# A change to a kernel

A Trainium2 kernel in Tile for eight cores. Each change is traced through the code before it is run; then its result is given, and at the end why.

## The inputs

From the reference program:

~~~python
kernel_name = 'mk_sandwich_d1_jaxref_r8_5c4851'
_drawn_inputs = setup_float32
def setup_float32(seed: int=0):
    np.random.seed(seed)
    _w = jnp.asarray
    def _L0_attn_setup():
        import jax, jax.numpy as jnp
        import numpy as np
        B, L, IN_DIM = (4, 256, 128)
        H, D = (16, 64)
        OUT_DIM = 128
        key = jax.random.key(0)
        k1, k2, k3 = jax.random.split(key, 3)
        inputs = jax.random.normal(k1, (B, L, IN_DIM), dtype=jnp.float32)
        W_qkv = jax.random.normal(k2, (IN_DIM, 3 * H * D), dtype=jnp.float32) * IN_DIM ** (-0.5)
        W_out = jax.random.normal(k3, (H * D, OUT_DIM), dtype=jnp.float32) * (H * D) ** (-0.5)
        return {'inputs': inputs, 'W_qkv': W_qkv, 'W_out': W_out}
    _L0_attn_in = _L0_attn_setup()
    def _L0_ffn_setup():
        import jax, jax.numpy as jnp
        import numpy as np
        D_MODEL = 128
        D_FF = 512
        N_EXPERTS = 8
        INIT_SCALE = 0.1
        def _trunc_normal(key, shape, std):
            return std * jax.random.truncated_normal(key, -2.0, 2.0, shape, dtype=jnp.float32)
        key = jax.random.key(0)
        ks = jax.random.split(key, 5)
        x = jax.random.normal(ks[0], (4, 128, D_MODEL), dtype=jnp.float32)
        router_W = _trunc_normal(ks[1], (D_MODEL, N_EXPERTS), INIT_SCALE / np.sqrt(D_MODEL))
        router_b = jnp.zeros((N_EXPERTS,), dtype=jnp.float32)
        W1 = _trunc_normal(ks[2], (N_EXPERTS, D_MODEL, D_FF), INIT_SCALE / np.sqrt(D_MODEL))
        b1 = jnp.zeros((N_EXPERTS, D_FF), dtype=jnp.float32)
        W2 = _trunc_normal(ks[3], (N_EXPERTS, D_FF, D_MODEL), INIT_SCALE / np.sqrt(D_FF))
        b2 = jnp.zeros((N_EXPERTS, D_MODEL), dtype=jnp.float32)
        return {'x': x, 'router_W': router_W, 'router_b': router_b, 'W1': W1, 'b1': b1, 'W2': W2, 'b2': b2}
    _L0_ffn_in = _L0_ffn_setup()
    _d = {'L0_attn_inputs': _L0_attn_in['inputs'], 'L0_attn_W_qkv': _L0_attn_in['W_qkv'], 'L0_attn_W_out': _L0_attn_in['W_out'], 'L0_ffn_router_W': _L0_ffn_in['router_W'], 'L0_ffn_router_b': _L0_ffn_in['router_b'], 'L0_ffn_W1': _L0_ffn_in['W1'], 'L0_ffn_b1': _L0_ffn_in['b1'], 'L0_ffn_W2': _L0_ffn_in['W2'], 'L0_ffn_b2': _L0_ffn_in['b2']}
    _x0 = _d['L0_attn_inputs']
    _d['L0_attn_inputs'] = jax.random.normal(jax.random.fold_in(jax.random.key(0), 1), (2, 1024, 128), dtype=_x0.dtype)
    del _x0
    return _d
def setup_float32(seed=0):
    import zlib
    import numpy as np
    out = dict(_drawn_inputs(seed))
    spreads = {'L0_ffn_router_b': (0.0, 0.1), 'L0_ffn_b1': (0.0, 0.1), 'L0_ffn_b2': (0.0, 0.1)}
    factors = {}
    for name, (base, spread) in spreads.items():
        noise = np.random.default_rng([zlib.crc32(name.encode()), seed]).standard_normal(out[name].shape)
        drawn = base * np.exp(spread * noise) if base else spread * noise
        out[name] = jnp.asarray(drawn.astype(out[name].dtype))
    for name, factor in factors.items():
        out[name] = (out[name] * factor).astype(out[name].dtype)
    return out
def setup_inputs():
    return {k: jnp.asarray(v).astype(jnp.bfloat16) for k, v in setup_float32(0).items()}
~~~

## The kernel

This version passes the check below.

~~~python
from contextlib import ExitStack
from concourse import mybir
import concourse.bass as bass
from concourse.masks import make_identity
F32 = mybir.dt.float32
F16 = mybir.dt.float16
BF = mybir.dt.bfloat16
U32 = mybir.dt.uint32
AF = mybir.ActivationFunctionType
ALU = mybir.AluOpType
GROUPS = [list(range(8))]
BANK = 2048
BOUND = (72 / 16) ** 2
def input_shard_spec():
    return {"L0_attn_inputs": (None, ("core_a", "core_b", "hbm"), None)}
def kernel(tc, ins, outs):
    nc = tc.nc
    x = ins["L0_attn_inputs"]
    wqkv = ins["L0_attn_W_qkv"]
    wout = ins["L0_attn_W_out"]
    rw = ins["L0_ffn_router_W"]
    rb = ins["L0_ffn_router_b"]
    w1 = ins["L0_ffn_W1"]
    b1 = ins["L0_ffn_b1"]
    w2 = ins["L0_ffn_W2"]
    b2 = ins["L0_ffn_b2"]
    out = outs[0]
    with ExitStack() as es:
        cst = es.enter_context(tc.sbuf_pool(name="cst", bufs=1))
        wk = es.enter_context(tc.sbuf_pool(name="wk", bufs=2))
        pP = es.enter_context(tc.sbuf_pool(name="pP", bufs=7))
        ps = es.enter_context(tc.psum_pool(name="ps", bufs=1))
        turn = {"S": 0, "M": 0, "z": 0}
        places = {"S": (0, 2), "M": (6, 7), "z": (0, 1, 2), "O": (4,)}
        def psum(kind, shape, dtype, name):
            n = turn.get(kind, 0)
            turn[kind] = n + 1
            spots = places[kind]
            return ps.tile(shape, dtype, name=f"{name}_{n}", offset=BANK * spots[n % len(spots)])
        xs = cst.tile([128, 2, 128], BF, name="xs")
        nc.sync.dma_start(out=xs[:], in_=x[:, :, :].rearrange("b p d -> p b d"))
        wq = cst.tile([128, 3, 128], BF, name="wq")
        pid = nc.scalar.partition_id()
        nc.scalar.dma_start(
            out=wq[:],
            in_=wqkv[:, :].rearrange("d (t c) -> d t c", t=3)[:, :, bass.ds(pid * 128, 128)],
        )
        nc.scalar.preload_act_table_set("natural_log_exp_and_others")
        eps = cst.tile([128, 1], F32, name="eps")
        nc.vector.memset(eps[:], 1e-5)
        warm = cst.tile([128, 512], F16, name="warm")
        nc.vector.memset(warm[:], 0.0)
        idle = ps.tile([128, 512], F32, name="idle", offset=BANK * 3)
        def keep_warm(n, idle=idle):
            for _ in range(n):
                nc.tensor.matmul(idle[:], lhsT=warm[:, 0:128], rhs=warm[:], start=True, stop=True)
        ident = cst.tile([128, 128], F16, name="ident")
        make_identity(nc, ident[:])
        identf = cst.tile([128, 128], F32, name="identf")
        make_identity(nc, identf[:])
        V = cst.tile([128, 16, 2, 65], F16, name="V")
        nc.gpsimd.memset(V[:, :, :, 64:65], 1.0)
        iota8 = cst.tile([128, 8], F32, name="iota8")
        nc.gpsimd.iota(iota8[:], pattern=[[1, 8]], base=0, channel_multiplier=0, allow_small_or_imprecise_dtypes=True)
        def ln_of(var, tag, scale=1.0, bias=None):
            lnv = wk.tile([128, 1], F32, name="lnv" + tag)
            nc.scalar.activation(lnv[:], var, AF.Ln, scale=scale, bias=eps[:] if bias is None else bias)
            return lnv
        def rstd_of(lnv, tag):
            r = wk.tile([128, 1], F32, name="r" + tag)
            nc.scalar.activation(r[:], lnv[:], AF.Exp, scale=-0.5)
            return r
        def stats(src, tag, pool=None):
            st = wk.tile([128, 6], F32, name="st" + tag)
            mv = (pool or wk).tile([128, 2], F32, name="mv" + tag)
            nc.vector.bn_stats(st[:], src)
            nc.vector.bn_aggr(mv[:], st[:])
            return mv
        XT = [cst.tile([128, 8, 128], F16, name=f"XT{b}") for b in range(2)]
        OT = [cst.tile([128, 8, 128], F16, name=f"OT{b}") for b in range(2)]
        ORx = [cst.tile([128, 8, 128], F16, name=f"OR{b}") for b in range(2)]
        OUTB = [cst.tile([128, 128], BF, name=f"OUTB{b}") for b in range(2)]
        PARTS = (((0, 128),), ((0, 64), (64, 128)))
        OUTG = [[cst.tile([(hi - lo) // 2, 8, 2, 128], BF, name=f"OUTG{b}{lo}") for lo, hi in PARTS[b]] for b in range(2)]
        bad = cst.tile([1, 1], F32, name="bad")
        FLG = cst.tile([1, 8, 1], F32, name="FLG")
        mesh = es.enter_context(ExitStack())
        cc = mesh.enter_context(tc.collective(
            replica_groups=GROUPS,
            shared_outs=[t[:] for t in XT + ORx + OUTG[0] + OUTG[1] + [FLG]], sems=8))
        def send(k, dst, src, **pat):
            cc = link[0]
            inc = cc.remote_dma_broadcast_einops(dst[:], src, remote_sem=cc.sems[k], **pat)
            cc.wait_inc(cc.sems[k], inc, acquire=[dst[:]])
        link = [cc]
        ET = mybir.EngineType
        order = es.enter_context(ExitStack())
        order.enter_context(tc.manual_schedule(engines={ET.PE, ET.Activation, ET.DVE}))
        st6 = [wk.tile([128, 6], F32, name=f"stx{b}") for b in range(2)]
        mvx = [cst.tile([128, 2], F32, name=f"mvx{b}") for b in range(2)]
        for b in range(2):
            nc.vector.bn_stats(st6[b][:], xs[:, b, :])
        for b in range(2):
            nc.vector.bn_aggr(mvx[b][:], st6[b][:])
        lnv = [cst.tile([128, 1], F32, name=f"lnx{b}") for b in range(2)]
        rx = [cst.tile([128, 1], F32, name=f"rx{b}") for b in range(2)]
        for b in range(2):
            nc.scalar.activation(lnv[b][:], mvx[b][:, 1:2], AF.Ln, bias=eps[:])
        for b in range(2):
            nc.scalar.activation(rx[b][:], lnv[b][:], AF.Exp, scale=-0.5)
        keep_warm(8)
        xn = []
        for b in range(2):
            t = cst.tile([128, 128], F16, name=f"xn{b}")
            nc.vector.tensor_scalar(t[:], xs[:, b, :], mvx[b][:, 0:1], rx[b][:], ALU.subtract, ALU.mult)
            xn.append(t)
        gram = ps.tile([128, 2, 64], F32, name="gram", offset=BANK * 4)
        grams = cst.tile([128, 2, 64], BF, name="grams")
        for b in range(2):
            pt = psum("M", [128, 128], F16, "pt")
            nc.tensor.transpose(pt[:], xn[b][:], ident[:])
            t = cst.tile([128, 128], F16, name=f"xnT{b}")
            nc.vector.tensor_copy(t[:], pt[:])
            send(b, XT[b], t[:], repeat="R p c -> S p R c")
            if b == 0:
                for t in range(2):
                    for h in range(2):
                        w = wq[:, t, 64 * h:64 * h + 64]
                        nc.tensor.matmul(gram[64 * h:64 * h + 64, t, :], lhsT=w, rhs=w, start=True, stop=True)
                nc.scalar.copy(grams[:], gram[:])
        prod = ps.tile([128, 64], F32, name="prod", offset=BANK * 5)
        for h in range(2):
            hs = slice(64 * h, 64 * h + 64)
            nc.tensor.matmul(prod[hs, :], lhsT=grams[hs, 0, :], rhs=grams[hs, 1, :], start=True, stop=True)
        keep_warm(3)
        rows = cst.tile([128, 1], F32, name="rows")
        ok = cst.tile([128, 1], F32, name="ok")
        def bound():
            nc.vector.tensor_reduce(rows[:], prod[:], mybir.AxisListType.X, ALU.add, apply_absolute_value=True)
            nc.vector.tensor_scalar(ok[:], rows[:], BOUND, None, ALU.is_le)
        xf32 = []
        xc32 = []
        vxe = []
        for b in range(2):
            t = cst.tile([128, 128], F32, name=f"xf32_{b}")
            nc.gpsimd.tensor_copy(t[:], xs[:, b, :])
            xf32.append(t)
            t = cst.tile([128, 128], F32, name=f"xc32_{b}")
            nc.gpsimd.tensor_scalar(t[:], xs[:, b, :], mvx[b][:, 0:1], None, ALU.subtract)
            xc32.append(t)
            t = cst.tile([128, 1], F32, name=f"vxe{b}")
            nc.gpsimd.tensor_scalar(t[:], mvx[b][:, 1:2], 1e-5, None, ALU.add)
            vxe.append(t)
        wo = cst.tile([128, 8, 128], BF, name="wo")
        w1s = cst.tile([128, 8, 128, 4], BF, name="w1s")
        w2s = cst.tile([128, 8, 4, 128], BF, name="w2s")
        b2r = cst.tile([128, 128], BF, name="b2r")
        sel = cst.tile([128, 8, 128], BF, name="sel")
        w1z = cst.tile([128, 8, 128, 4], BF, name="w1z")
        rwz = cst.tile([128, 8], BF, name="rwz")
        rbs = cst.tile([1, 8], BF, name="rbs")
        XF = [cst.tile([128, 128], F32, name=f"XF{b}") for b in range(2)]
        for b in range(2):
            nc.gpsimd.memset(XF[b][:, 0:1], 1.0)
        nc.gpsimd.memset(b2r[:], 0.0)
        nc.gpsimd.memset(sel[:], 1.0)
        nc.gpsimd.affine_select(out=sel[:], in_=sel[:], pattern=[[-1, 8], [0, 128]], compare_op=ALU.is_equal, fill=0.0, base=0, channel_multiplier=1)
        rwb = cst.tile([128, 8], BF, name="rwb")
        rwf = cst.tile([128, 8], F32, name="rwf")
        def load_weights():
            gate = cst.tile([1, 1], F16, name="gate")
            g = nc.sync.dma_start(out=gate[:], in_=XT[1][0:1, 0, 0:1])
            loads = [
                (wo[:], wout[:, :].rearrange("(r p) n -> p r n", p=128)),
                (rwb[:, :], rw[:, :]),
                (rbs[:, :], rb[:].unsqueeze(0)),
                (rwz[:, :], rw[0:1, :].to_broadcast([128, 8])),
                (b2r[0:8, :], b2[:, :]),
            ]
            for e in range(0, 8, 4):
                loads.append((w1s[:, e:e + 4, :, :], w1[e:e + 4, :, :].rearrange("e d (p c) -> d e p c", c=4)))
                loads.append((w1z[:, e:e + 4, :, :].rearrange("d e p c -> d e (p c)"), w1[e:e + 4, 0, :].unsqueeze(0).to_broadcast([128, 4, 512])))
            for e in range(0, 8, 4):
                loads.append((w2s[:, e:e + 4, :, :], w2[e:e + 4, :, :].rearrange("e (p c) n -> p e c n", c=4)))
            with tc.issue_after(g.ins):
                for dst, src in loads:
                    nc.sync.dma_start(out=dst, in_=src)
        def less_row0(*experts):
            for e in experts:
                nc.vector.tensor_tensor(w1s[:, e, :, :], w1s[:, e, :, :], w1z[:, e, :, :], ALU.subtract)
            lo, n = experts[0], len(experts)
            nc.sync.dma_start(out=w1s[0:1, lo:lo + n, :, :], in_=b1[lo:lo + n, :].rearrange("e (p c) -> e p c", c=4).unsqueeze(0))
        def router_weight():
            nc.vector.tensor_tensor(rwf[:], rwb[:], rwz[:], ALU.subtract)
            nc.vector.tensor_copy(rwf[0:1, :], rbs[:])
        KT = [[cst.tile([128, 512], F16, name=f"KT{b}{c}") for c in range(2)] for b in range(2)]
        QT = [[cst.tile([128, 512], F16, name=f"QT{b}{c}") for c in range(2)] for b in range(2)]
        def proj(b, c, t):
            xc = XT[b][:, 4 * c:4 * c + 4, :].rearrange("p r c -> p (r c)")
            pm = psum("M", [128, 512], F32, "pm")
            nc.tensor.matmul(pm[:], lhsT=wq[:, t, :], rhs=xc, start=True, stop=True)
            if t:
                nc.vector.tensor_scalar(KT[b][c][:], pm[:], ok[:], None, ALU.mult)
            else:
                nc.vector.tensor_copy(QT[b][c][:], pm[:])
        def proj_first():
            xc = XT[0][:, 0:4, :].rearrange("p r c -> p (r c)")
            for bank, t, lo, hi, eng in ((6, 1, 0, 128, 0), (4, 0, 0, 256, 1), (5, 0, 256, 512, 0), (7, 1, 128, 512, 1)):
                pm = ps.tile([128, 512], F32, name=f"pf{bank}", offset=BANK * bank)
                nc.tensor.matmul(pm[:, 0:hi - lo], lhsT=wq[:, t, :], rhs=xc[:, lo:hi], start=True, stop=True)
                dst = (QT, KT)[t][0][0][:, lo:hi]
                if t and eng:
                    nc.scalar.activation(dst, pm[:, 0:hi - lo], AF.Copy, scale=ok[:])
                elif t:
                    nc.vector.tensor_scalar(dst, pm[:, 0:hi - lo], ok[:], None, ALU.mult)
                elif eng:
                    nc.scalar.copy(dst, pm[:, 0:hi - lo])
                else:
                    nc.vector.tensor_copy(dst, pm[:, 0:hi - lo])
        def projv(b, c):
            pm = psum("M", [128, 4, 128], F32, "pm")
            for t in range(4):
                nc.tensor.matmul(pm[:, t, :], lhsT=XT[b][:, 4 * c + t, :], rhs=wq[:, 2, :], start=True, stop=True)
            blk = 8 * b + 4 * c
            nc.vector.tensor_copy(V[:, blk:blk + 4, :, 0:64], pm[:].rearrange("p t (h e) -> p t h e", h=2))
        steps = []
        for b in range(2):
            for c in range(2):
                js = list(range(4 * c + 4))
                packs = [[(j, 128 * max(0, j - 4 * c))] for j in js[:-2]] + [[(js[-2], 0), (js[-1], 256)]]
                if (b, c) == (1, 1):
                    packs = [packs[i] for i in (0, 4, 5, 6, 1, 2, 3)]
                for i, pk in enumerate(packs):
                    steps.append((b, c, pk, i == 0, i == len(packs) - 1))
        RC = cst.tile([128, 4, 2, 4], F32, name="RC")
        Pt = {}
        otile = {}
        def scores(k):
            b, c, pk, first, last = steps[k]
            s = psum("S", [128, 2, 512], F32, "s")
            for j, col in pk:
                n = 512 - 128 * max(0, j - 4 * c)
                for h in range(2):
                    nc.tensor.matmul(
                        s[:, h, col:col + n],
                        lhsT=KT[b][j // 4][64 * h:64 * h + 64, 128 * (j % 4):128 * (j % 4) + 128],
                        rhs=QT[b][c][64 * h:64 * h + 64, 512 - n:512],
                        start=True, stop=True)
            lo = pk[0][1]
            hi = pk[-1][1] + 512 - 128 * max(0, pk[-1][0] - 4 * c)
            P = pP.tile([128, 2, 512], F16, name="P", tag="P")
            nc.scalar.activation(P[:, :, lo:hi], s[:, :, lo:hi], AF.Exp, scale=0.125)
            for j, col in pk:
                if j >= 4 * c:
                    dg = P[:, :, col:col + 128]
                    nc.gpsimd.affine_select(out=dg, in_=dg, pattern=[[0, 2], [1, 128]], compare_op=ALU.is_ge, fill=0.0, base=0, channel_multiplier=-1)
            Pt[k] = P
        def scores_first():
            P = pP.tile([128, 2, 512], F16, name="P", tag="P")
            for lo in (0, 256):
                s = psum("S", [128, 2, 512], F32, "s")
                for h in range(2):
                    hs = slice(64 * h, 64 * h + 64)
                    nc.tensor.matmul(s[:, h, lo:lo + 256], lhsT=KT[0][0][hs, 0:128], rhs=QT[0][0][hs, lo:lo + 256], start=True, stop=True)
                nc.scalar.activation(P[:, :, lo:lo + 256], s[:, :, lo:lo + 256], AF.Exp, scale=0.125)
                if lo == 0:
                    dg = P[:, :, 0:128]
                    nc.gpsimd.affine_select(out=dg, in_=dg, pattern=[[0, 2], [1, 128]], compare_op=ALU.is_ge, fill=0.0, base=0, channel_multiplier=-1)
            Pt[0] = P
        def values(k):
            b, c, pk, first, last = steps[k]
            if first:
                otile[b, c] = psum("O", [128, 2, 512], F32, "o")
            o = otile[b, c]
            P = Pt.pop(k)
            for j, col in pk:
                q0 = max(0, j - 4 * c)
                order = list(range(q0 + 1, 4)) + [q0] if j >= 4 * c else list(range(4))
                for h in range(2):
                    for i, qb in enumerate(order):
                        nc.tensor.matmul(
                            o[:, h, 65 * qb:65 * qb + 65],
                            lhsT=P[:, h, col + 128 * (qb - q0):col + 128 * (qb - q0) + 128],
                            rhs=V[:, 8 * b + j, h, :],
                            start=(j == 0 and i == 0), stop=(last and j == pk[-1][0]), skip_group_check=True)
        onorm = {}
        def norm_sums(b, c):
            rc = RC[:, 2 * b + c, :, :]
            nc.vector.reciprocal(rc, otile[b, c][:, :, 0:260].rearrange("p h (q e) -> p h q e", e=65)[:, :, :, 64])
        def normalise(b, c):
            oo = otile[b, c][:, :, 0:260].rearrange("p h (q e) -> p h q e", e=65)
            rc = RC[:, 2 * b + c, :, :]
            on = wk.tile([128, 4, 2, 64], F16, name="on")
            for q in range(0, 4, 2):
                nc.vector.tensor_tensor(
                    on[:, q:q + 2, :, :].rearrange("p q h e -> p h q e"), oo[:, :, q:q + 2, 0:64],
                    rc[:, :, q:q + 2].unsqueeze(3).to_broadcast([128, 2, 2, 64]), ALU.mult)
            onorm[b, c] = on
        def flip(b, c):
            on = onorm.pop((b, c))
            split = (b, c) == (1, 1)
            pt = psum("M", [128, 4, 128], F16, "ptO")
            pt2 = psum("z", [128, 4, 128], F16, "ptO2") if split else pt
            for q in range(4):
                nc.tensor.transpose((pt2 if q > 1 else pt)[:, q, :], on[:, q, :, :].rearrange("p h e -> p (h e)"), ident[:])
            if split:
                nc.vector.tensor_copy(OT[b][:, 4:6, :], pt[:, 0:2, :])
                nc.scalar.copy(OT[b][:, 6:8, :], pt2[:, 2:4, :])
            else:
                nc.vector.tensor_copy(OT[b][:, 4 * c:4 * c + 4, :], pt[:])
        def exchange(b):
            send(2 + b, ORx[b], OT[b][:], rearrange="R p S c -> S p R c")
        F = {}
        def small(name):
            return wk.tile([128, 1], F32, name=name)
        def front1(b):
            a = psum("M", [128, 128], F32, "a")
            for r in range(8):
                nc.tensor.matmul(a[:], lhsT=ORx[b][:, r, :], rhs=wo[:, r, :], start=(r == 0), stop=(r == 7))
            mva = stats(a[:], "a")
            junk = wk.tile([128, 128], F32, name="junk")
            cov = small("cov")
            nc.vector.scalar_tensor_tensor(junk[:], a[:], 1.0 / 64, xc32[b][:], ALU.mult, ALU.mult, accum_out=cov[:])
            F[b] = dict(a=a, mva=mva, cov=cov, acc=[None, None], h={}, y={})
        def front2(b):
            F[b]["la"] = ln_of(F[b]["mva"][:, 1:2], "a")
        def front2b(b):
            F[b]["ra"] = rstd_of(F[b]["la"], "a")
        def front3(b):
            f = F[b]
            tv = small("tv")
            nc.vector.scalar_tensor_tensor(tv[:], f["mva"][:, 1:2], f["ra"][:], f["cov"][:], ALU.mult, ALU.add)
            mr = small("mr")
            nc.vector.tensor_tensor(mr[:], f["mva"][:, 0:1], f["ra"][:], ALU.mult)
            mu = small("mu")
            nc.vector.tensor_tensor(mu[:], mr[:], mvx[b][:, 0:1], ALU.add)
            f.update(tv=tv, mr=mr, mu=mu)
        def front4(b):
            F[b]["lu"] = ln_of(F[b]["tv"][:], "u", scale=F[b]["ra"][:], bias=vxe[b][:])
        def front4b(b):
            F[b]["ru"] = rstd_of(F[b]["lu"], "u")
        def front5(b):
            f = F[b]
            u = wk.tile([128, 128], F32, name="u")
            nc.vector.scalar_tensor_tensor(u[:], f["a"][:], f["ra"][:], xf32[b][:], ALU.mult, ALU.add)
            x2 = wk.tile([128, 128], F32, name="x2")
            nc.gpsimd.tensor_scalar(x2[:], u[:], f["mr"][:], None, ALU.subtract)
            f.update(u=u, x2=x2)
        def front6(b):
            f = F[b]
            nc.vector.tensor_scalar(XF[b][:, 1:128], f["u"][:, 1:128], f["mu"][:], f["ru"][:], ALU.subtract, ALU.mult)
        def front7(b):
            f = F[b]
            pt = psum("M", [128, 128], F32, "ptx")
            nc.tensor.transpose(pt[:], XF[b][:], identf[:])
            xT16 = wk.tile([128, 128], BF, name="xT16")
            nc.vector.tensor_copy(xT16[:], pt[:])
            f.update(xT16=xT16, ptx=pt)
        def front8(b):
            xT32 = wk.tile([128, 128], F32, name="xT32")
            nc.vector.tensor_copy(xT32[:], F[b]["ptx"][:])
            F[b]["xT32"] = xT32
        def router1(b):
            f = F[b]
            pl = psum("M", [128, 8], F32, "pl")
            nc.tensor.matmul(pl[:], lhsT=f["xT32"][:], rhs=rwf[:], start=True, stop=True)
            lg = pl
            mx = wk.tile([128, 8], F32, name="mx")
            nc.vector.max(out=mx[:], in_=lg[:])
            nmx = small("nmx")
            nc.vector.tensor_scalar(nmx[:], mx[:, 0:1], -1.0, None, ALU.mult)
            ix = wk.tile([128, 8], U32, name="ix")
            nc.vector.max_index(ix[:], mx[:], lg[:])
            f.update(lg=lg, nmx=nmx, ix=ix)
        def router2(b):
            f = F[b]
            ex = wk.tile([128, 8], F32, name="ex")
            sm = small("sm")
            nc.scalar.activation(ex[:], f["lg"][:], AF.Exp, bias=f["nmx"][:], accum_out=sm[:])
            f["sm"] = sm
        def router3(b):
            f = F[b]
            ixf = small("ixf")
            nc.vector.tensor_copy(ixf[:], f["ix"][:, 0:1])
            g = small("g")
            nc.vector.reciprocal(g[:], f["sm"][:])
            f.update(ixf=ixf, g=g)
        def router4(b):
            f = F[b]
            gt = wk.tile([128, 8], F32, name="gt")
            nc.vector.tensor_scalar(gt[:], iota8[:], f["ixf"][:], f["g"][:], ALU.is_equal, ALU.mult)
            f["gt"] = gt
        ON_DVE = ((2,), ())
        def up(b, e):
            z = psum("z", [128, 4, 128], F32, "z")
            F[b]["h"][e] = z
            for c in range(4):
                nc.tensor.matmul(z[:, c, :], lhsT=w1s[:, e, :, c], rhs=F[b]["xT16"][:], start=(c == 0), stop=(c == 3), skip_group_check=True)
        def relu(b, e):
            z = F[b]["h"][e]
            hT = wk.tile([128, 4, 128], BF, name="hT", tag="hT", bufs=6)
            if e in ON_DVE[b]:
                nc.vector.tensor_scalar(hT[:], z[:], 0.0, None, ALU.max)
            else:
                nc.scalar.activation(hT[:], z[:], AF.Relu)
            F[b]["h"][e] = hT
        def start_y(b, k):
            y = ps.tile([128, 3, 128], F32, name=f"y{b}{k}", offset=BANK * (3 + k))
            for i in range(3 if k < 2 else 2):
                nc.tensor.matmul(y[:, i, :], lhsT=sel[:, k + 3 * i, :], rhs=b2r[:], start=(i == 0), stop=False, skip_group_check=True)
            F[b]["y"][k] = y
        def down(b, e):
            f = F[b]
            k = e % 3
            if k not in f["y"]:
                start_y(b, k)
            yv = f["y"][k][:, e // 3, :]
            hT = f["h"].pop(e)
            for c in range(4):
                nc.tensor.matmul(yv, lhsT=hT[:, c, :], rhs=w2s[:, e, c, :], start=False, stop=(c == 3), skip_group_check=True)
        def gather_y(b, e):
            f = F[b]
            gt = f["gt"]
            yv = f["y"][e % 3][:, e // 3, :]
            odd = (e in (4, 6)) if b else (e % 2 if e < 6 else 0)
            def join():
                both = wk.tile([128, 128], F32, name="accboth")
                nc.vector.tensor_tensor(both[:], f["acc"][0][:], f["acc"][1][:], ALU.add)
                f["acc"][0] = both
            if (b, e) == (0, 6):
                join()
            nacc = wk.tile([128, 128], F32, name="acc", tag=f"acc{b}{int(odd)}", bufs=2)
            if f["acc"][odd] is None:
                nc.vector.tensor_scalar(nacc[:], yv, gt[:, e:e + 1], None, ALU.mult)
            else:
                nc.vector.scalar_tensor_tensor(nacc[:], yv, gt[:, e:e + 1], f["acc"][odd][:], ALU.mult, ALU.add)
            f["acc"][odd] = nacc
            if (b, e) == (1, 7):
                join()
        def range_check():
            rc = RC[:].rearrange("p g h q -> p (g h q)")
            low = cst.tile([128, 32], F32, name="low")
            nc.gpsimd.tensor_scalar(low[:], rc, 2.0 ** -15, ok[:], ALU.is_ge, ALU.mult)
            high = cst.tile([128, 32], F32, name="high")
            nc.gpsimd.tensor_scalar(high[:], rc, 2.0 ** 9, None, ALU.is_le)
            both = cst.tile([128, 32], F32, name="both")
            nc.gpsimd.tensor_tensor(both[:], low[:], high[:], ALU.mult)
            mine = cst.tile([1, 1], F32, name="mine")
            out_of = cst.tile([128, 32], F32, name="out_of")
            nc.gpsimd.tensor_scalar(out_of[:], both[:], -1.0, 1.0, ALU.mult, ALU.add)
            nc.gpsimd.tensor_reduce(mine[:], out_of[:], mybir.AxisListType.XYZWC, ALU.max)
            send(7, FLG, mine[:], repeat="R p c -> S p R c")
            nc.gpsimd.tensor_reduce(bad[:], FLG[:].rearrange("p r c -> p (r c)"), mybir.AxisListType.XYZWC, ALU.max)
        def back1(b):
            F[b]["stf"] = wk.tile([128, 6], F32, name="stf")
            nc.vector.bn_stats(F[b]["stf"][:], F[b]["acc"][0][:])
        def back4(b):
            F[b]["mvf"] = wk.tile([128, 2], F32, name="mvf")
            nc.vector.bn_aggr(F[b]["mvf"][:], F[b]["stf"][:])
        def back2(b):
            f = F[b]
            f["ac"] = wk.tile([128, 128], F32, name="ac")
            (nc.vector if b else nc.gpsimd).tensor_scalar(f["ac"][:], f["acc"][0][:], f["mvf"][:, 0:1], None, ALU.subtract)
            F[b]["lf"] = ln_of(F[b]["mvf"][:, 1:2], "f")
        def back5(b):
            F[b]["rf"] = rstd_of(F[b]["lf"], "f")
        def back3(b):
            f = F[b]
            if b:
                nc.vector.scalar_tensor_tensor(OUTB[b][:], f["ac"][:], f["rf"][:], f["x2"][:], ALU.mult, ALU.add)
            else:
                nc.gpsimd.tensor_scalar(f["ac"][:], f["ac"][:], f["rf"][:], None, ALU.mult)
                nc.gpsimd.tensor_tensor(OUTB[b][:], f["ac"][:], f["x2"][:], ALU.add)
            for i, (lo, hi) in enumerate(PARTS[b]):
                send(4 + b + i, OUTG[b][i], OUTB[b][lo:hi, :], repeat="R (q t) c -> S q R t c", sizes={"t": 2})
            for i, (lo, hi) in enumerate(PARTS[b]):
                nc.sync.dma_start(
                    out=out[b, :, :].rearrange("(r q t) d -> q r (t d)", q=64, t=2)[lo // 2:hi // 2, :, :],
                    in_=OUTG[b][i][:].rearrange("q r t d -> q r (t d)"))
        bound()
        load_weights()
        proj_first()
        extra = {
            0: [lambda: projv(0, 0), lambda: proj(0, 1, 0)],
            2: [lambda: proj(0, 1, 1)],
            3: [lambda: proj(1, 0, 1)],
            4: [lambda: proj(1, 0, 0)],
            5: [lambda: projv(0, 1)],
            6: [lambda: proj(1, 1, 0)],
            9: [lambda: less_row0(0, 1), router_weight],
            10: [lambda: proj(1, 1, 1)],
            12: [lambda: projv(1, 0)],
            13: [lambda: less_row0(2)],
            14: [lambda: projv(1, 1), lambda: less_row0(3, 4)],
            17: [lambda: front1(0), lambda: front2(0)],
            18: [lambda: front2b(0), lambda: less_row0(5, 6, 7), lambda: front3(0)],
            19: [lambda: front4(0), lambda: front4b(0), lambda: front5(0)],
        }
        nsteps = len(steps)
        retired = {2: [0], 3: [1], 4: [2], 7: [3], 8: [4, 5], 9: [6], 10: [7], 11: [8, 9],
                   14: [10, 11], 15: [12], 17: [13, 14], 18: [15, 16], 19: [17]}
        flips = {11: (0, 0), 13: (0, 1), 18: (1, 0)}
        def retire(k):
            b, c, _, first, last = steps[k]
            values(k)
            if last:
                norm_sums(b, c)
                if (b, c) == (1, 1):
                    front6(0)
                normalise(b, c)
        for k in range(nsteps):
            if k:
                scores(k)
            else:
                scores_first()
            for fn in extra.get(k, ()):
                fn()
            for done in retired.get(k, ()):
                retire(done)
            if k in flips:
                flip(*flips[k])
                if flips[k] == (0, 1):
                    exchange(0)
        retire(18)
        retire(19)
        keep_warm(2, ps.tile([128, 512], F32, name="idle2", offset=BANK * 2))
        start_y(0, 0)
        front7(0)
        flip(1, 1)
        exchange(1)
        front8(0)
        up(0, 0)
        up(0, 1)
        router1(0)
        up(0, 2)
        relu(0, 0)
        relu(0, 1)
        relu(0, 2)
        router2(0)
        router3(0)
        router4(0)
        down(0, 0)
        up(0, 3)
        relu(0, 3)
        up(0, 4)
        relu(0, 4)
        gather_y(0, 0)
        front1(1)
        front2(1)
        front2b(1)
        down(0, 1)
        gather_y(0, 1)
        up(0, 5)
        front3(1)
        front4(1)
        front4b(1)
        relu(0, 5)
        front5(1)
        down(0, 2)
        front6(1)
        down(0, 3)
        up(0, 6)
        down(0, 4)
        up(0, 7)
        gather_y(0, 2)
        gather_y(0, 3)
        relu(0, 6)
        relu(0, 7)
        front7(1)
        down(0, 5)
        down(0, 6)
        up(1, 0)
        relu(1, 0)
        front8(1)
        gather_y(0, 4)
        gather_y(0, 5)
        router1(1)
        up(1, 1)
        relu(1, 1)
        router2(1)
        up(1, 2)
        relu(1, 2)
        down(0, 7)
        up(1, 3)
        gather_y(0, 6)
        gather_y(0, 7)
        router3(1)
        back1(0)
        router4(1)
        back4(0)
        relu(1, 3)
        range_check()
        up(1, 4)
        back2(0)
        down(1, 0)
        gather_y(1, 0)
        relu(1, 4)
        down(1, 1)
        back5(0)
        gather_y(1, 1)
        up(1, 5)
        relu(1, 5)
        down(1, 2)
        gather_y(1, 2)
        back3(0)
        up(1, 6)
        relu(1, 6)
        down(1, 3)
        gather_y(1, 3)
        up(1, 7)
        relu(1, 7)
        down(1, 4)
        gather_y(1, 4)
        down(1, 5)
        gather_y(1, 5)
        down(1, 6)
        gather_y(1, 6)
        down(1, 7)
        gather_y(1, 7)
        back1(1)
        back4(1)
        back2(1)
        back5(1)
        redo = nc.values_load(bad[:].bitcast(mybir.dt.int32))
        back3(1)
        order.close()
        mesh.close()
        with tc.If(redo != 0):
            K32 = [cst.tile([128, 1024], F32, name=f"K32_{b}") for b in range(2)]
            Q32 = [cst.tile([128, 1024], F32, name=f"Q32_{b}") for b in range(2)]
            def shifted(b):
                for c in range(2):
                    xc = XT[b][:, 4 * c:4 * c + 4, :].rearrange("p r c -> p (r c)")
                    for t, dst in ((0, Q32[b]), (1, K32[b])):
                        pm = psum("M", [128, 512], F32, "pm")
                        nc.tensor.matmul(pm[:], lhsT=wq[:, t, :], rhs=xc, start=True, stop=True)
                        nc.scalar.copy(dst[:, 512 * c:512 * c + 512], pm[:])
                for qb in range(8):
                    n = 128 * qb + 128
                    on = wk.tile([128, 2, 64], F16, name="son")
                    for h in range(2):
                        rows = slice(64 * h, 64 * h + 64)
                        s = psum("S", [128, 2, 512], F32, "ss")
                        for c in range((n + 511) // 512):
                            m = min(512, n - 512 * c)
                            nc.tensor.matmul(s[:, c, 0:m], lhsT=Q32[b][rows, 128 * qb:128 * qb + 128], rhs=K32[b][rows, 512 * c:512 * c + m], start=True, stop=True)
                        sb = wk.tile([128, 1024], F32, name="ssb")
                        nc.scalar.activation(sb[:, 0:n], s[:].rearrange("p c k -> p (c k)")[:, 0:n], AF.Copy, scale=0.125)
                        dg = sb[:, n - 128:n]
                        nc.gpsimd.affine_select(out=dg, in_=dg, pattern=[[-1, 128]], compare_op=ALU.is_ge, fill=-1e30, base=0, channel_multiplier=1)
                        top = small("top")
                        nc.vector.tensor_reduce(top[:], sb[:, 0:n], mybir.AxisListType.X, ALU.max)
                        ntop = small("ntop")
                        nc.gpsimd.tensor_scalar(ntop[:], top[:], -1.0, None, ALU.mult)
                        P = wk.tile([128, 1024], F16, name="sP")
                        total = small("total")
                        nc.scalar.activation(P[:, 0:n], sb[:, 0:n], AF.Exp, bias=ntop[:], accum_out=total[:])
                        rt = small("rt")
                        nc.vector.reciprocal(rt[:], total[:])
                        o = psum("O", [128, 64], F32, "so")
                        for k0 in range(0, qb + 1, 4):
                            kn = min(4, qb + 1 - k0)
                            pt = psum("M", [128, 4, 128], F16, "spt")
                            for kb in range(kn):
                                nc.tensor.transpose(pt[:, kb, :], P[:, 128 * (k0 + kb):128 * (k0 + kb) + 128], ident[:])
                            PT = wk.tile([128, 4, 128], F16, name="sPT")
                            nc.vector.tensor_copy(PT[:, 0:kn, :], pt[:, 0:kn, :])
                            for kb in range(kn):
                                nc.tensor.matmul(o[:], lhsT=PT[:, kb, :], rhs=V[:, 8 * b + k0 + kb, h, 0:64], start=(k0 + kb == 0), stop=(k0 + kb == qb))
                        nc.scalar.activation(on[:, h, :], o[:], AF.Copy, scale=rt[:])
                    pt = psum("M", [128, 128], F16, "spo")
                    nc.tensor.transpose(pt[:], on[:].rearrange("p h e -> p (h e)"), ident[:])
                    nc.scalar.copy(OT[b][:, qb, :], pt[:])
            for b in range(2):
                shifted(b)
            with tc.collective(replica_groups=GROUPS, shared_outs=[t[:] for t in ORx + OUTG[0] + OUTG[1]], sems=7) as again:
                link[0] = again
                for b in range(2):
                    exchange(b)
                    for step in (front1, front2, front2b, front3, front4, front4b, front5, front6, front7, front8, router1, router2, router3, router4):
                        step(b)
                    for e in range(8):
                        up(b, e)
                        relu(b, e)
                        down(b, e)
                    for e in range(8):
                        gather_y(b, e)
                    for step in (back1, back4, back2, back5, back3):
                        step(b)
~~~

## The check

Each version is built for the chip and then run in the instruction-level simulator with its race detector on. The run must end, and the outputs must be finite and agree with the reference within bounds. A version can fail by a data race, a semaphore race, a deadlock, NaN or inf, wrong values, a read of memory that it has not written, or a refusal by the build. The simulator fills memory that was never written with NaN and refuses most reads of bytes that still belong to an earlier tile. Tile gives a tile its slot at its first write; tiles of one tag take their slots in the order in which the code first writes them, while other ready work may be reordered; a deadlock over slots is found when the kernel is built. The race detector takes semaphore waits and drains, with what follows from them, as order. Queue order serves between TensorE's matmuls and transposes, except in the row-tile case below; on another engine it does not order a compute instruction's write after an earlier compute instruction's read, whatever the distance. It also counts as data races, when nothing orders them, two engines on one PSUM bank and 32-partition quadrant, reads included; two matmuls from different row tiles of one tiling mode into one bank and quadrant; and two Pool instructions in which different Q7 cores both read or both write the same 16 partitions, the cores being counted from each operand's start partition. A wait on an engine's compute instruction covers its earlier compute instructions. Most reads of SBUF or PSUM bytes last written under another tensor's name are refused, padding included.

## Change 1, to the kernel above

~~~diff
--- before.py
+++ after.py
@@ -11,6 +11,7 @@
 GROUPS = [list(range(8))]
 BANK = 2048
 BOUND = (72 / 16) ** 2
+HALF = (slice(0, 64), slice(64, 128))
 def input_shard_spec():
     return {"L0_attn_inputs": (None, ("core_a", "core_b", "hbm"), None)}
 def kernel(tc, ins, outs):
@@ -198,7 +199,8 @@
         def proj(b, c, t):
             xc = XT[b][:, 4 * c:4 * c + 4, :].rearrange("p r c -> p (r c)")
             pm = psum("M", [128, 512], F32, "pm")
-            nc.tensor.matmul(pm[:], lhsT=wq[:, t, :], rhs=xc, start=True, stop=True)
+            for n, (lo, g) in enumerate(((0, 0), (256, 1), (0, 1), (256, 0))):
+                nc.tensor.matmul(pm[:, lo:lo + 256], lhsT=wq[HALF[g], t, :], rhs=xc[HALF[g], lo:lo + 256], start=n < 1, stop=n > 1, skip_group_check=True)
             if t:
                 nc.vector.tensor_scalar(KT[b][c][:], pm[:], ok[:], None, ALU.mult)
             else:
@@ -219,8 +221,9 @@
                     nc.vector.tensor_copy(dst, pm[:, 0:hi - lo])
         def projv(b, c):
             pm = psum("M", [128, 4, 128], F32, "pm")
-            for t in range(4):
-                nc.tensor.matmul(pm[:, t, :], lhsT=XT[b][:, 4 * c + t, :], rhs=wq[:, 2, :], start=True, stop=True)
+            for t in (0, 2):
+                for n, (r, g) in enumerate(((t, 0), (t + 1, 1), (t, 1), (t + 1, 0))):
+                    nc.tensor.matmul(pm[:, r, :], lhsT=XT[b][HALF[g], 4 * c + r, :], rhs=wq[HALF[g], 2, :], start=(t == 0 and n < 1), stop=n > 1, skip_group_check=True)
             blk = 8 * b + 4 * c
             nc.vector.tensor_copy(V[:, blk:blk + 4, :, 0:64], pm[:].rearrange("p t (h e) -> p t h e", h=2))
         steps = []
@@ -276,13 +279,13 @@
             for j, col in pk:
                 q0 = max(0, j - 4 * c)
                 order = list(range(q0 + 1, 4)) + [q0] if j >= 4 * c else list(range(4))
-                for h in range(2):
-                    for i, qb in enumerate(order):
+                for i, qb in enumerate(order):
+                    for n, (h, g) in enumerate(((0, 0), (1, 1), (0, 1), (1, 0))):
                         nc.tensor.matmul(
                             o[:, h, 65 * qb:65 * qb + 65],
-                            lhsT=P[:, h, col + 128 * (qb - q0):col + 128 * (qb - q0) + 128],
-                            rhs=V[:, 8 * b + j, h, :],
-                            start=(j == 0 and i == 0), stop=(last and j == pk[-1][0]), skip_group_check=True)
+                            lhsT=P[HALF[g], h, col + 128 * (qb - q0):col + 128 * (qb - q0) + 128],
+                            rhs=V[HALF[g], 8 * b + j, h, :],
+                            start=(j == 0 and i == 0 and n < 2), stop=(n > 1 and last and j == pk[-1][0]), skip_group_check=True)
         onorm = {}
         def norm_sums(b, c):
             rc = RC[:, 2 * b + c, :, :]
~~~

### Trace

1. Hunks, in order.
   - Header: adds the module constant `HALF`, two 64-partition slices.
   - `proj`: one K=128 matmul into `pm` (tag kind "M", bank 6 or 7) becomes four K=64 matmuls over two 256-column halves, with new start/stop flags.
   - `projv`: four K=128 matmuls into `pm[:, t, :]` (kind "M") become eight K=64 matmuls, with a single start.
   - `values`: the loops over `h` and `qb` are exchanged, and each K=128 matmul into `o` (banks 4 and 5) becomes two K=64 matmuls. New flags there too. No pool, tag, semaphore or tile size changes.

2. Names. `HALF` is set at module level before `kernel`. The loop variables `n`, `r`, `g`, `h` are local to their functions. In `proj`, the parameter `t` is not rebound, so `if t:` still selects the right branch. In `values`, `g` is only the half index. Nothing unbound.

3. Operand legality. `wq[HALF[1], t, :]` and `xc[HALF[1], ...]` both start at partition 64 with 64 rows, so lhsT and rhs agree. `xc` is the rearranged `[128, 512]` view, so the slice `[HALF[g], lo:lo + 256]` has shape [64, 256]. In `values`, `P[HALF[g], h, ...]` is [64, 128] and `V[HALF[g], 8 * b + j, h, :]` is [64, 65]. Each output is 128 partitions, one bank at most. Row tiles at 0 and 64 are already used by `scores`. Legal.

4. Is the sum complete? `proj` runs (0,0), (256,1), (0,1), (256,0): columns 0:256 get halves 0 and 1, columns 256:512 get halves 1 and 0. Both sums cover all 128 rows. `projv` with t=0 runs r=0 g0, r=1 g1, r=0 g1, r=1 g0; with t=2 the same for r=2 and r=3. `values` runs h0 g0, h1 g1, h0 g1, h1 g0 for each `qb`. Every product is formed once.

5. Do the start flags keep the accumulation right, given in-order execution? The Trainium skill's PSUM page says a `first_mm` matmul clears the bits of the whole 2 KiB bank on the written quadrants, and that a later matmul overwrites where the bit is clear. In `proj`, n=0 starts and clears the bank; n=1 finds 256:512 clear and overwrites; n=2 and n=3 accumulate. In `projv`, only t=0, n=0 starts; r=1, 2, 3 overwrite at first touch and then add. In `values`, the condition `j == 0 and i == 0 and n < 2` gives one start in bank 4 (h=0) and one in bank 5 (h=1); n=2 and n=3 add; later `qb` columns overwrite on first touch. For step (1,1) the reordered packs still begin with index 0, hence j=0, and for (0,0), j=0 gives order [1,2,3,0], with the start at qb=1. The flags are arithmetically sound; wrong sums do not come from them.

6. Which row tile and which bank does each matmul use? First trip: `scores_first()` at k=0, then `extra[0]` calls `projv(0, 0)`. `pm` is `[128, 4, 128]` F32, 2048 bytes per partition, exactly one bank from `places["M"] = (6, 7)`. Its first instruction is lhsT `XT[0][0:64, 0, :]`, rhs `wq[0:64, 2, :]`, out `pm[:, 0, :]`: row tile 0, all four quadrants. Its second is lhsT `XT[0][64:128, 1, :]`, rhs `wq[64:128, 2, :]`, out `pm[:, 1, :]`: row tile 64, the same bank, the same four quadrants. Columns 0:128 against 128:256 do not separate them, since the collision is by bank and quadrant.

7. Does anything order those two? Both are TensorE instructions, adjacent in the manual schedule, with no instruction of another engine between them and no wait of PE upon its own result. Queue order is all there is, and the check accepts queue order between TensorE matmuls and transposes except across row tiles of one tiling mode that write one bank and quadrant. The PSUM page quotes that different row tiles may not access one bank at the same time and that software must synchronise them; it reports error 1004 at four or more fp32 columns per matmul. Here there are 128. Not ordered: a PSUM bank conflict.

8. Could matmul completion in program order save it? The TensorE page shows row-tiled matmuls starting about 4 ns apart and running together, which is the concurrency that makes the two writes overlap. Finishing in order does not keep them apart in time. The suspicion stands.

9. `proj(0, 1, 0)`, also at k=0: n=0 writes `pm[:, 0:256]` from row tile 0, n=1 writes `pm[:, 256:512]` from row tile 64, one bank. Same conflict. It recurs at `proj(0, 1, 1)`, k=2, and in the last call, `projv(1, 1)` at k=14.

10. `values` pairs adjacent matmuls on different banks: n=0 bank 4 with g=0, n=1 bank 5 with g=1. That pair is clean. But n=2 is h=0, g=1, in bank 4, and may start behind n=1 on its own row tile while n=0, g=0, is still writing bank 4. Likewise n=3 (bank 5, g=0) against n=1. No wait lies between them; the same fault, at `retire(0)` in k=2.

11. Contrast with the existing row-tiled code, to see that the hazard is new. `scores` sends h=0 and h=1 to `s[:, h, ...]`, whose stride of 512 F32 puts them in two banks. `prod[hs, :]` puts the two row tiles on partitions 0:64 and 64:128, different quadrants. Both keep row tiles apart; the changed places do not.

12. Other readers. The evacuations by DVE of `pm` and the reads of `otile` come after all the writing matmuls and depend on them as before. No unwritten bytes are read: the halves of `XT`, `wq`, `P` and `V` are the same bytes as before.

13. Weighing. Sums, flags, shapes and names hold. The certain fault on every schedule is two row tiles of 64 writing one bank and quadrant with nothing but queue order between them, first met in `projv(0, 0)`. Forecast: the race detector reports a PSUM data race there; any wrong value would come behind it.

Verdict before the run: it fails with a data race (chance of passing: 4 in 100).

### Result

The version failed with a data race.

~~~text
concourse.bass_interp.WorkerRaceCondition: Worker process crashed during simulation: 1 (exit code 1), 2 (exit code 1), 4 (exit code 1), 5 (exit code 1), 7 (exit code 1), 8 (exit code 1)
Worker 1 raised bass_rust.PsumBankConflict: PSUM bank conflict (core 0): PE WRITE(pm_2_280) and the earlier PE WRITE(pm_2_280) both use PSUM bank 6, partitions 0-31, and nothing orders them: the earlier instruction is PE instruction #56 and engine PE is only synchronized with PE instructions through #44. PSUM collision: two Tensor Engine matmuls from different row tiles (stationary operands at SBUF partitions 0 and 64, tiling mode 64x128) write the same PSUM bank quadrant (partitions 0-127 and 0-127) without ordering. The PE array runs different row tiles of one tiling mode concurrently; on tr [cut]
Prior Instruction I-281 :  PE Matmult out=[dt.float32@pm_2_280_set:[[512, 128], [1, 128]]] in=[dt.bfloat16@wq_108_set+256:[[384, 64], [1, 128]], dt.float16@XT0_132_set:[[1024, 64], [1, 128]]] start_tensor_calc=True stop_tensor_calc=False tile_size=(64, 128) tile_position=(0, 0) ldweights=False  layer=timed_kernel
Current Instruction I-282 :  PE Matmult out=[dt.float32@pm_2_280_set+128:[[512, 128], [1, 128]]] in=[dt.bfloat16@wq_108_set+24832:[[384, 64], [1, 128]], dt.float16@XT0_132_set+65664:[[1024, 64], [1, 128]]] start_tensor_calc=False stop_tensor_calc=False tile_size=(64, 128) tile_position=(64, 0) ldweights=False  layer=timed_kernel
Prior Instruction Traceback:
File "kernel.py", line 520, in kernel
fn()
File "kernel.py", line 487, in <lambda>
0: [lambda: projv(0, 0), lambda: proj(0, 1, 0)],
File "kernel.py", line 226, in projv
nc.tensor.matmul(pm[:, r, :], lhsT=XT[b][HALF[g], 4 * c + r, :], rhs=wq[HALF[g], 2, :], start=(t == 0 and n < 1), stop=n > 1, skip_group_check=True)
~~~

## Trying a fix

Steps 6, 7 and 10 hold: I-281 and I-282 are `projv`'s row tiles 0 and 64 in bank 6. Each half needs its own bank. "M" has two, summed on DVE; `values` would need four with none spare, so only its row split goes. `proj` is mended alike.

~~~diff
--- before.py
+++ after.py
@@ -199,11 +199,14 @@
         def proj(b, c, t):
             xc = XT[b][:, 4 * c:4 * c + 4, :].rearrange("p r c -> p (r c)")
-            pm = psum("M", [128, 512], F32, "pm")
-            for n, (lo, g) in enumerate(((0, 0), (256, 1), (0, 1), (256, 0))):
-                nc.tensor.matmul(pm[:, lo:lo + 256], lhsT=wq[HALF[g], t, :], rhs=xc[HALF[g], lo:lo + 256], start=n < 1, stop=n > 1, skip_group_check=True)
+            pm = [psum("M", [128, 512], F32, "pm") for _ in range(2)]
+            for lo, g in ((0, 0), (256, 1), (0, 1), (256, 0)):
+                nc.tensor.matmul(pm[g][:, lo:lo + 256], lhsT=wq[HALF[g], t, :], rhs=xc[HALF[g], lo:lo + 256], start=True, stop=True)
+            half = wk.tile([128, 512], F32, name="half")
             if t:
-                nc.vector.tensor_scalar(KT[b][c][:], pm[:], ok[:], None, ALU.mult)
+                nc.vector.tensor_scalar(half[:], pm[0][:], ok[:], None, ALU.mult)
+                nc.vector.scalar_tensor_tensor(KT[b][c][:], pm[1][:], ok[:], half[:], ALU.mult, ALU.add)
             else:
-                nc.vector.tensor_copy(QT[b][c][:], pm[:])
+                nc.vector.tensor_copy(half[:], pm[0][:])
+                nc.vector.tensor_tensor(QT[b][c][:], pm[1][:], half[:], ALU.add)
         def proj_first():
             xc = XT[0][:, 0:4, :].rearrange("p r c -> p (r c)")
@@ -221,10 +224,14 @@
                     nc.vector.tensor_copy(dst, pm[:, 0:hi - lo])
         def projv(b, c):
-            pm = psum("M", [128, 4, 128], F32, "pm")
+            pm = [psum("M", [128, 4, 128], F32, "pm") for _ in range(2)]
             for t in (0, 2):
-                for n, (r, g) in enumerate(((t, 0), (t + 1, 1), (t, 1), (t + 1, 0))):
-                    nc.tensor.matmul(pm[:, r, :], lhsT=XT[b][HALF[g], 4 * c + r, :], rhs=wq[HALF[g], 2, :], start=(t == 0 and n < 1), stop=n > 1, skip_group_check=True)
+                for r, g in ((t, 0), (t + 1, 1), (t, 1), (t + 1, 0)):
+                    nc.tensor.matmul(pm[g][:, r, :], lhsT=XT[b][HALF[g], 4 * c + r, :], rhs=wq[HALF[g], 2, :], start=True, stop=True)
+            halfv = wk.tile([128, 4, 128], F32, name="halfv")
+            nc.vector.tensor_copy(halfv[:], pm[0][:])
             blk = 8 * b + 4 * c
-            nc.vector.tensor_copy(V[:, blk:blk + 4, :, 0:64], pm[:].rearrange("p t (h e) -> p t h e", h=2))
+            nc.vector.tensor_tensor(
+                V[:, blk:blk + 4, :, 0:64], pm[1][:].rearrange("p t (h e) -> p t h e", h=2),
+                halfv[:].rearrange("p t (h e) -> p t h e", h=2), ALU.add)
         steps = []
         for b in range(2):
@@ -281,10 +288,10 @@
                 order = list(range(q0 + 1, 4)) + [q0] if j >= 4 * c else list(range(4))
                 for i, qb in enumerate(order):
-                    for n, (h, g) in enumerate(((0, 0), (1, 1), (0, 1), (1, 0))):
+                    for h in range(2):
                         nc.tensor.matmul(
                             o[:, h, 65 * qb:65 * qb + 65],
-                            lhsT=P[HALF[g], h, col + 128 * (qb - q0):col + 128 * (qb - q0) + 128],
-                            rhs=V[HALF[g], 8 * b + j, h, :],
-                            start=(j == 0 and i == 0 and n < 2), stop=(n > 1 and last and j == pk[-1][0]), skip_group_check=True)
+                            lhsT=P[:, h, col + 128 * (qb - q0):col + 128 * (qb - q0) + 128],
+                            rhs=V[:, 8 * b + j, h, :],
+                            start=(j == 0 and i == 0), stop=(last and j == pk[-1][0]), skip_group_check=True)
         onorm = {}
         def norm_sums(b, c):
~~~

Within each call, row tile 0 and row tile 64 now write different "M" banks; a later tile there waits for the DVE reads. Each DVE add has one PSUM input. The ten projections take twenty turns instead of ten, so later parity stays. `half` and `halfv` add 8 KiB per partition with `bufs=2`, which should fit. `values` uses full rows in two banks. Remaining risk is mainly an unforeseen build or ordering limit. Chance of passing: 90 in 100.

The patched version passed the check.

The run confirms the repair of `projv` and `proj` together with full-row `values`; no hunk ran alone, and the patched version was not run on a chip. It cures the fault: the two row tiles write separate "M" banks and DVE adds the halves. Given up are the row split in `values` and, since each projection takes both "M" banks, some overlap between successive projections. The exchanged loops in `values` stay.

## Why change 1 failed

The deciding rule, in the message and on the Trainium skill's PSUM page, is that different row tiles of one tiling mode may not write one bank and quadrant unordered; disjoint columns do not help. Before the change, these matmuls contracted over all 128 partitions, so queue order served. A chip would be harmed: that page measured error 1004 at four or more fp32 columns, and here there are 128.

The trace in hindsight. Steps 6 and 7 decided it: they named the bank, the row tiles and the missing order for exactly the pair in the message. Steps 9 and 10 follow from the same rule, but the failing run stopped before those places. In the patched version `proj` and `projv` keep row tiles of 64 in separate banks, while `values` contracts over all 128 partitions. The flags that step 5 reasons about were not run as written to the end: the first run stopped at the second matmul of `projv(0, 0)`, and the patched version has other start and stop flags. Its `values` shares with them that one start per bank serves the later columns. No step rested on left-out lines.

To carry over. When a matmul is split along its contraction into 64-partition halves, list for each piece the row tile (start partition of the stationary operand) and the PSUM bank and quadrants it writes. Two row tiles of one tiling mode that write one bank and quadrant need a real ordering, whether they accumulate or not and even when their columns are disjoint; otherwise give each half its own bank and add the two afterwards.
